# A change to a kernel

A Trainium2 kernel in raw Bass. Each change is traced through the code before it is run; then its result is given, and at the end why.

## The inputs

From the reference program:

~~~python
kernel_name = 'mk_lm_tower_d4_tok_ids256_r4_b9722d'
~~~

The reference program's inputs, by name, type and shape:

~~~text
x: int32 [4, 512]
mask_BSS_b0_1: bool [4, 512, 512]
fside_BSS_rel_dist: float32 [4, 512, 512]
L0_tok_atom_embed: float32 [100, 64]
L0_tok_neighbor_embed: float32 [100, 64]
L0_tok_w_rd: float32 [64]
L0_tok_w1: float32 [128, 64]
L0_tok_b1: float32 [64]
L0_tok_gamma: float32 [64]
L0_tok_beta: float32 [64]
L0_tok_w2: float32 [64, 64]
L0_tok_b2: float32 [64]
L0_attn_Wks: float32 [8, 64, 32]
L0_attn_Wqs: float32 [8, 64, 32]
L0_attn_Wvs: float32 [8, 64, 64]
L0_attn_Wo: float32 [8, 64, 64]
L0_ffn_gate_w: float32 [64, 16]
L0_ffn_gate_b: float32 [16]
L0_ffn_w1: float32 [16, 64, 128]
L0_ffn_b1: float32 [16, 128]
L0_ffn_w2: float32 [16, 128, 64]
L0_ffn_b2: float32 [16, 64]
L0_ffn_gamma: float32 [64]
L0_ffn_beta: float32 [64]
L1_attn_Wq: float32 [64, 64]
L1_attn_Wk: float32 [64, 64]
L1_attn_Wv: float32 [64, 64]
L1_ffn_W_gat: float32 [64, 16]
L1_ffn_att_src: float32 [4, 4]
L1_ffn_att_dst: float32 [4, 4]
L1_ffn_b_gat: float32 [16]
L1_ffn_ln_gamma: float32 [16]
L1_ffn_ln_beta: float32 [16]
L1_ffn_W1: float32 [4, 64, 128]
L1_ffn_b1: float32 [4, 128]
L1_ffn_W2: float32 [4, 128, 64]
L1_ffn_b2: float32 [4, 64]
L1_ffn_edge_index: int32 [2, 262144]
L2_attn_W_qkv: float32 [192, 64]
L2_attn_b_qkv: float32 [192]
L2_attn_kln_w: float32 [16, 1, 4]
L2_attn_kln_b: float32 [16, 1, 4]
L2_attn_vln_w: float32 [16, 1, 4]
L2_attn_vln_b: float32 [16, 1, 4]
L2_attn_W_proj: float32 [64, 64]
L2_attn_b_proj: float32 [64]
L2_ffn_router_w: float32 [8, 64]
L2_ffn_w1: float32 [8, 64, 64]
L2_ffn_b1: float32 [8, 64]
L2_ffn_w2: float32 [8, 64, 64]
L2_ffn_b2: float32 [8, 64]
L3_attn_Q: float32 [8, 32, 64]
L3_attn_K: float32 [8, 32, 64]
L3_attn_VO: float32 [8, 64, 64]
L3_ffn_ln1_w: float32 [64]
L3_ffn_ln2_w: float32 [64]
L3_ffn_wq: float32 [64, 64]
L3_ffn_wk: float32 [32, 64]
L3_ffn_wv: float32 [32, 64]
L3_ffn_wo: float32 [64, 64]
L3_ffn_router_w: float32 [8, 64]
L3_ffn_w1: float32 [8, 170, 64]
L3_ffn_w2: float32 [8, 64, 170]
L3_ffn_w3: float32 [8, 170, 64]
~~~

## The kernel

This version passes the check below. Parts that the changes do not touch are left out, as marked.

~~~python
from contextlib import ExitStack, contextmanager, nullcontext
import numpy as np
import concourse.bass as bass
from concourse import mybir
F32 = mybir.dt.float32
BF16 = mybir.dt.bfloat16
I32 = mybir.dt.int32
F8 = mybir.dt.float8e5
U8 = mybir.dt.uint8
U32 = mybir.dt.uint32
ALU = mybir.AluOpType
ACT = mybir.ActivationFunctionType
AX = mybir.AxisListType
P = 128
B, S, D = 4, 512, 64
NT = B * S // P
TB = S // P
# ... lines 18 to 23 left out
class Signal:
    def __init__(self, ctx, nc, name):
        self.sem = ctx.enter_context(nc.semaphore(name))
        self.count = 0
# ... lines 28 to 39 left out
CONSTS = {"ident": 128, "twin": 64, "pick": 16, "drop": 64, "last": 1, "lower": 128, "causal": 128, "iota": 128, "col": 1, "heads": 64, "cos": 512, "sin": 512, "hi": 16, "bins": 32, "own": 32, "eps": 2}
def constants():
# ... lines 42 to 48 left out
    at["ident"][:] = np.eye(P)
# ... lines 50 to 76 left out
def _program(nc, T, out, ctx):
# ... lines 78 to 85 left out
    PS = ctx.enter_context(nc.psum_tensor("PS", [P, 8, 512], F32))
    PSh = PS[:].rearrange("p b n -> p (b n)").bitcast(BF16).rearrange("p (b n) -> p b n", b=8)
    @contextmanager
    def stage(pe=0, act=0, dve=0, pool=0, trips=1):
        per = lambda n: n if trips > 1 else 0
        marks = [(tensor_done, pe), (scalar_done, act), (vector_done, dve), (pool_done, pool)]
        with nc.Block() as block:
            made = []
            def tally(signal, n, i=0):
                t = Tally(signal, signal.count, per(n), i)
# ... lines 96 to 100 left out
        for s, n in marks:
            assert any(t.k for t, _ in made if t.s is s) == bool(n), s.sem
            for t, _ in made:
                assert t.s is not s or t.k in (0, n), (s.sem.name, t.k, n)
            s.count += n * trips
# ... lines 106 to 123 left out
    for group, a, end in ((last_weights, 0, KEYS), (late_weights, KEYS, KEYS + EDGE)):
        for n in group:
            rows, cols = T["w_" + n].shape
            W["w_" + n] = late[0:rows, a:a + cols]
# ... lines 128 to 134 left out
    ident = C["ident"]
    def flat(t):
        return t[:].rearrange("p a b -> p (a b)")
    def transposed(src, dst, width=D):
        with stage(pe=NT, act=4) as (block, tallies):
            @block.tensor
            def _(eng):
                pe, _, _, _ = tallies()
                for t in range(NT):
                    cols = slice((t % 4) * P, (t % 4 + 1) * P)
                    if width == 2 * D:
                        nc.tensor.matmul(PS[0:D, t // 4, cols], src[:, t, :], ident, start=True, stop=True)
                        nc.tensor.matmul(PS[D:2 * D, t // 4, cols], src[:, t, :], ident, start=True, stop=True, skip_group_check=True).then_inc(pe.up(), 1)
                    else:
                        nc.tensor.transpose(PS[0:width, t // 4, cols], src[:, t, :], ident).then_inc(pe.up(), 1)
            @block.scalar
            def _(eng):
                pe, act, _, _ = tallies()
                for c in range(4):
                    eng.wait_ge(tensor_done.sem, pe.at(4 * c + 4))
                    nc.scalar.copy(dst[:, c * 512:(c + 1) * 512], PS[0:width, c, :]).then_inc(act.up(), 1)
    def normalised(src, dst, eps=LN_EPS, center=True, gamma=None, beta=None, turned=None, act_fn=None, eps_out=None):
# ... lines 157 to 189 left out
        if turned is not None:
            transposed(dst, turned, turned.shape[0])
# ... lines 192 to 223 left out
    def part(at, shape, dt=F32, rows=P):
        words = int(np.prod(shape)) * (1 if dt == U8 else 4) // 4
        v = arena[0:rows, at:at + words]
# ... lines 227 to 269 left out
    def softmax_attention(nh, G, batch, project, vo_src, vo_of, values, dst, scale, ones=1.0, causal=False, rope=None):
# ... lines 271 to 295 left out
        bank = lambda u: 2 * (number[u] % 3)
        base = {x: x.count for x in (vo_turned, vo_ready, xo_ready, proj_done, roped, qk_ready, rows_done, max_done, split_done, max_turned, max_ready, cols_done,
# ... lines 298 to 314 left out
        with nc.Block() as block:
            @block.tensor
            def _(eng):
# ... lines 318 to 330 left out
                def rows(s):
# ... lines 332 to 397 left out
                for s in range(TB):
                    rows(s)
                maxima(0)
                if TB < U:
                    rows(TB)
                eng.wait_ge(vo_ready.sem, at(vo_ready, 2))
                eng.wait_ge(xo_ready.sem, at(xo_ready, 3))
                for s in range(U + 1):
# ... lines 406 to 416 left out
                    if s + ahead < U:
                        rows(s + ahead)
# ... lines 419 to 428 left out
            def _(eng):
                def qk(g):
# ... lines 431 to 434 left out
                    nc.scalar.copy(QT[:, g % 3, :], PS[:, a, :]).then_inc(qk_ready.sem, 1)
                    nc.scalar.copy(KT[:, g % 3, :], PS[:, a + 1, :]).then_inc(qk_ready.sem, 1)
                def maxima(g):
                    eng.wait_ge(max_turned.sem, at(max_turned, g))
                    nc.scalar.copy(MT[:, g % 2, :], PSh[:, bank(("T", g, 0)), 0:S]).then_inc(max_ready.sem, 1)
                def contexts(g):
                    for p in range(NPAIR):
                        eng.wait_ge(mixed.sem, at(mixed, g * NPAIR + p))
                        nc.scalar.copy(CT[:, p, :], PS[:, 6 + p, :]).then_inc(ctx_ready.sem, 1)
# ... lines 444 to 573 left out
        for signal, k in ((vo_turned, 1), (vo_ready, 3), (xo_ready, 4), (proj_done, G * PU), (roped, 2 * PU * G if rope else 0), (qk_ready, 2 * G), (rows_done, U * NPAIR),
# ... lines 575 to 577 left out
            signal.count += k
# ... lines 579 to 582 left out
    turned = Signal(ctx, nc, "keys_turned")
# ... lines 584 to 589 left out
    def linear_attention(G, batch, project, vo_src, vo_of, values, dst, eps):
# ... lines 591 to 608 left out
        bank = lambda u: 2 * (number[u] % 3)
        base = {x: x.count for x in (vo_turned, vo_ready, xo_ready, proj_done, elu_part, qk_ready, diag_done, masked, turned, keys_ready, state_done, state_ready,
# ... lines 611 to 625 left out
        with nc.Block() as block:
# ... lines 627 to 631 left out
            def _(eng):
# ... lines 633 to 656 left out
                def turn(g):
                    a = slot(("T", g, 0))
                    for c in range(TB - 1):
                        ins = nc.tensor.transpose(PS[:, a, chunk(c)], KT[:, g % 3, chunk(c)], ident)
                    ins.then_inc(turned.sem, 1)
# ... lines 662 to 720 left out
            def _(eng):
# ... lines 722 to 733 left out
                for g in range(G):
                    a = bank(("T", g, 0))
                    eng.wait_ge(turned.sem, at(turned, g))
                    nc.scalar.copy(KK[:], PS[:, a, 0:(TB - 1) * P].rearrange("p (c n) -> p c n", n=P)).then_inc(keys_ready.sem, 1)
                    eng.wait_ge(state_done.sem, at(state_done, g))
                    nc.scalar.copy(SS[:], PS[:, a + 1, 0:(TB - 1) * D].rearrange("p (c n) -> p c n", n=D)).then_inc(state_ready.sem, 1)
                    if g + 2 < G:
                        elu(g + 2)
                    for p in range(2):
                        eng.wait_ge(mixed.sem, at(mixed, 2 * g + p))
                        nc.scalar.copy(CT[:, p, :], PS[:, 6 + p, :]).then_inc(ctx_ready.sem, 1)
# ... lines 745 to 809 left out
        for signal, k in ((vo_turned, 1), (vo_ready, 3), (xo_ready, 2), (proj_done, G), (elu_part, 4 * G), (qk_ready, 2 * G), (diag_done, 2 * G), (masked, 2 * G), (turned, G),
                          (keys_ready, G), (state_done, G), (state_ready, G), (mixed, 2 * G), (ctx_ready, 2 * G), (heads_out, 2 * G), (norm_step, 4 * G),
                          (heads_normed, 2 * G), (heads_added, 4 * G - 4), (last_added, 4)):
            signal.count += k
    def weight_products(pairs, dst, split):
        with stage(pe=1, act=1) as (block, tallies):
# ... lines 816 to 822 left out
            def _(eng):
                pe, act, _, _ = tallies()
                eng.wait_ge(tensor_done.sem, pe.at(1))
                nc.scalar.copy(dst[:, 0:len(pairs) * D], PS[0:D, 0, 0:len(pairs) * D]).then_inc(act.up(), 1)
# ... lines 827 to 851 left out
    def experts(E, T, rows, w1, w2, act_fn, gate, base, dst, b1=None, w3=None, b2=None, store=False, aside=None, block=None, entered=None, between=None):
        tiles = [(b, i) for b in range(B) for i in range(T)]
        U = len(tiles)
        u0, g0, d0, t0 = up_done.count, gates_done.count, down_done.count, turned_done.count
        h0, m0, k0, c0, a0 = hidden_done.count, mixed_done.count, gated_done.count, out_copied.count, out_added.count
# ... lines 857 to 864 left out
        with nullcontext(block) as block:
# ... lines 866 to 879 left out
            def _(eng):
                def up(n):
# ... lines 882 to 887 left out
                    ins = nc.tensor.matmul(PS[0:rows, up_bank(n), :], w1(i)[r], XT2[r, b * S:(b + 1) * S], start=True, stop=True)
                    if w3:
                        ins = nc.tensor.matmul(PS[0:rows, w3_bank(n), :], w3(i)[r], XT2[r, b * S:(b + 1) * S], start=True, stop=True)
# ... lines 891 to 903 left out
                def down(n):
# ... lines 905 to 917 left out
                    nc.tensor.matmul(PS[half(i), out_bank(b), :], w2(i), HG[0:rows, n % 4, :],
# ... lines 919 to 940 left out
            def _(eng):
                for n in range(U + LAG):
                    if n == RU:
                        entered["gates_out"]()
                    if n < U:
# ... lines 946 to 953 left out
                        nc.scalar.activation(HA[0:rows, n % 3, :], PS[0:rows, up_bank(n), :], act_fn, bias=bias).then_inc(hidden_done.sem, 1)
                    if n >= 3 and n - 3 < U and tiles[n - 3][1] == T - 1:
                        b = tiles[n - 3][0]
                        eng.wait_ge(down_done.sem, d0 + (b + 1) * T)
                        if b >= 2:
                            eng.wait_ge(turned_done.sem, t0 + b - 1)
                        nc.scalar.copy(OT[:, b % 2, :], PS[:, out_bank(b), :]).then_inc(out_copied.sem, 1)
            @block.vector
            def _(eng):
                for n in range(U + LAG + 2):
                    if n < U:
                        eng.wait_ge(hidden_done.sem, h0 + n + 1)
                        if w3:
                            ha = HA[0:rows, n % 3, :]
                            if n >= 2:
                                eng.wait_ge(gated_done.sem, k0 + n - 1)
                            nc.vector.tensor_tensor(HM[0:rows, n % 2, :], ha, PS[0:rows, w3_bank(n), :], ALU.mult).then_inc(mixed_done.sem, 1)
                            eng.wait_ge(mixed_done.sem, m0 + n + 1)
                            ha = HM[0:rows, n % 2, :]
                        else:
                            ha = HA[0:rows, n % 3, :]
                        eng.wait_ge(gates_done.sem, g0 + n + 1)
                        if n >= 4:
                            eng.wait_ge(down_done.sem, d0 + n - 3)
                        nc.vector.tensor_tensor(HG[0:rows, n % 4, :], ha, PS[0:rows, gate_bank(n), :], ALU.mult).then_inc(gated_done.sem, 1)
# ... lines 979 to 982 left out
                    if LAG + 1 <= n < U + LAG + 1 and tiles[n - LAG - 1][1] == T - 1:
                        b = tiles[n - LAG - 1][0]
                        y = slice(b * TB, (b + 1) * TB)
                        eng.wait_ge(turned_done.sem, t0 + b + 1)
                        nc.vector.tensor_tensor(dst[:, y, :], PS[:, out_bank(b), 0:TB * D].rearrange("p (t d) -> p t d", d=D), base[:, y, :], ALU.add).then_inc(out_added.sem, 1)
                eng.wait_ge(out_added.sem, a0 + B)
        for signal, k in ((up_done, U), (gates_done, U), (down_done, U), (turned_done, B), (hidden_done, U), (mixed_done, U if w3 else 0),
                          (gated_done, U), (out_copied, B), (out_added, B)):
            signal.count += k
# ... lines 992 to 1039 left out
    def features(w, srcs_T, dst, scale=None, bias=None):
        rows = dst.shape[0]
        with stage(pe=4, act=4) as (block, tallies):
            @block.tensor
            def _(eng):
                pe, _, _, _ = tallies()
                for c in range(4):
                    terms = w(c) if callable(w) else [(w, srcs_T[:, c * S:(c + 1) * S])]
                    for j, (l, r) in enumerate(terms):
                        ins = nc.tensor.matmul(PS[0:rows, c, :], l, r, start=(j == 0), stop=(j == len(terms) - 1))
                    ins.then_inc(pe.up(), 1)
            @block.scalar
            def _(eng):
                pe, act, _, _ = tallies()
                for c in range(4):
                    eng.wait_ge(tensor_done.sem, pe.at(c + 1))
                    nc.scalar.activation(dst[:, c * S:(c + 1) * S], PS[0:rows, c, :], ACT.Identity,
# ... lines 1057 to 1061 left out
    ids = part(14336, [N], I32, rows=ATOMS)
# ... lines 1063 to 1067 left out
    MV = sb("MV", [D, 8 * D])
# ... lines 1069 to 1071 left out
    NF = XT
# ... lines 1073 to 1146 left out
    def opening():
        with nc.Block() as block:
# ... lines 1149 to 1161 left out
            def _(eng):
                v = nc.gpsimd
                eng.wait_ge(first_in.sem, 16 * (2 + len(FIRST)))
                v.tensor_copy(identh[:], ident).then_inc(made.sem, 1)
                v.tensor_scalar(notident[:], ident, -1.0, 1.0, ALU.mult, ALU.add).then_inc(made.sem, 1)
# ... lines 1167 to 1278 left out
            def _(eng):
# ... lines 1280 to 1307 left out
                def turn(t):
# ... lines 1309 to 1312 left out
                    ins = nc.tensor.transpose(PS[0:D, t // TB, (t % TB) * P:(t % TB + 1) * P], X[:, t, :], ident)
# ... lines 1314 to 1325 left out
                for c in range(4):
                    nc.tensor.matmul(PS[0:D, c, :], w("atom_embed"), OH[:, c * S:(c + 1) * S], start=True, stop=True).then_inc(embedded.sem, 1)
                for t in range(NT):
                    ins = nc.tensor.matmul(PS[:, 4 + t // 8, (t % 8) * D:(t % 8 + 1) * D], OH[:, t * P:(t + 1) * P], w("neighbor_embed"), start=True, stop=True)
                    if t % 8 == 7:
                        ins.then_inc(near_done.sem, 1)
                bin_chunk(0)
                for b in range(B):
                    for j in range(TB):
                        near_sum(b, j)
                    bin_chunk(1 + b)
                for t in range(8):
                    joint(t)
                bin_chunk(5)
                for t in range(8, NT):
                    joint(t)
                for k in range(6, 10):
                    bin_chunk(k)
                for c in range(2):
                    for t in range(8):
                        turn(8 * c + t)
                    bin_chunk(10 + c)
                for c in range(2):
                    for t in range(8):
                        token(8 * c + t)
                    bin_chunk(12 + c)
                for k in range(14, NCH):
                    bin_chunk(k)
            @block.scalar
            def _(eng):
                eng.dma_start(ids[:], T["ids"].partition_broadcast(ATOMS)).then_inc(first_in.sem, 16)
                for n in FIRST:
                    eng.dma_start(W[n][:], held(n)).then_inc(first_in.sem, 16)
                for c in range(4):
                    eng.wait_ge(embedded.sem, c + 1)
                    nc.scalar.copy(ET[:, c * S:(c + 1) * S], PS[0:D, c, :]).then_inc(embed_out.sem, 1)
                for c in range(2):
                    eng.wait_ge(near_done.sem, c + 1)
                    nc.scalar.copy(NB[:, c * 8:(c + 1) * 8, :], PS[:, 4 + c, :].rearrange("p (t n) -> p t n", n=D)).then_inc(near_out.sem, 1)
                eng.wait_ge(keyed.sem, 5)
                def bins_out(m):
                    eng.wait_ge(binned.sem, 2 * m + 2)
                    for e in range(4):
                        own = slice(32 * e, 32 * e + 32)
                        nc.scalar.copy(counted_sets[own, 4 * m:4 * m + 4], PS[own, 6 + m % 2, :].rearrange("p (g n) -> p g n", n=P)[:, :, own]).then_inc(binned_out.sem, 1)
                for b in range(B):
                    eng.wait_ge(near_summed.sem, b + 1)
                    nc.scalar.activation(NF[:, b * S:(b + 1) * S], PS[0:D, b, :], ACT.Identity, bias=0.0, scale=w("w_rd")).then_inc(near_copied.sem, 1)
                    if b % 2 == 0:
                        bins_out(b // 2)
                bins_out(2)
                eng.wait_ge(spread_out.sem, 6)
                nc.scalar.activation(st[:, 3, :], st[:, 2, :], ACT.Sqrt).then_inc(rooted.sem, 1)
                bins_out(3)
                eng.wait_ge(spread_out.sem, 10)
                nc.scalar.activation(X[:], X[:], ACT.Silu).then_inc(lit.sem, 1)
                for c in range(4):
                    eng.wait_ge(lit_turned.sem, c + 1)
                    nc.scalar.copy(XT[:, c * S:(c + 1) * S], PS[0:D, c, :]).then_inc(lit_copied.sem, 1)
                    if c == 1:
                        bins_out(4)
                for m in range(5, SETS):
                    bins_out(m)
                eng.wait_ge(binned_out.sem, 4 * SETS)
    opening()
    picked = lambda e, n: pickh[:, e:e + 1].to_broadcast([P, n])
    one_gate = lambda e: [(slice(0, P), picked(e, P))]
    norm_steps = [Signal(ctx, nc, "norm_steps_q%d" % q) for q in range(4)]
    norm_roots = [Signal(ctx, nc, "norm_squares_and_roots_q%d" % q) for q in range(4)]
    gate_steps = [Signal(ctx, nc, "gate_steps_h%d" % h) for h in range(2)]
    gate_exps = [Signal(ctx, nc, "gate_exps_h%d" % h) for h in range(2)]
    weights_scaled = Signal(ctx, nc, "weights_scaled")
    table_set = Signal(ctx, nc, "table_set")
    idle = sb("idle", [P, 2])
    products_done = Signal(ctx, nc, "products_done")
# ... lines 1401 to 1406 stand in the diff
    gates_copied = Signal(ctx, nc, "even_gates_copied")
    gates_cast = Signal(ctx, nc, "odd_gates_copied")
    class Norm:
        def __init__(self, src, dst, eps=LN_EPS, center=True, gamma=None, beta=None, plus=None):
            self.src, self.dst, self.eps, self.center, self.gamma, self.beta, self.plus = src, dst, eps, center, gamma, beta, plus
            self.done = (5 if center else 3) + (gamma is not None) + (beta is not None)
            self.steps = self.done + (plus is not None)
    def entry(norms=(), turned=None, proj=(), gates=None, products=None, scales=(), late=False, aside=None, block=None, then=None, beside=None):
        quarter = lambda q: slice(q * TB, (q + 1) * TB)
        first = [sum(m.steps for m in norms[:i]) for i in range(len(norms))]
        NS = sum(m.steps for m in norms)
# ... lines 1418 to 1424 stand in the diff
        ready = first[-1] + norms[-1].done if norms else 0
        when = [{}, {}]
        single = len(proj) == 1
        bank = lambda j, h: 4 + 2 * (h if single else j)
        column = lambda t: t % 8 // 2 if single else t // 2
        with (nc.Block() if block is None else nullcontext(block)) as block:
            if aside is not None:
                @block.gpsimd
                def _(eng):
                    aside(eng)
            if late:
                @block.sync
                def _(eng):
                    eng.wait_ge(late_in.sem, 16 * len(LATE))
            @block.vector
            def _(eng):
                v = nc.vector
                def norm(m, i, q):
                    own, tq = norm_steps[q], quarter(q)
                    base = nv[q] + first[norms.index(m)]
                    root = na[q] + 2 * norms.index(m)
                    x = m.src[:, tq]
                    if i or base > nv[q]:
                        eng.wait_ge(own.sem, base + i)
                    k = i if m.center else i + 2
                    if k == 0:
                        v.reduce_sum(st[:, 0, tq], x, axis=AX.X).then_inc(own.sem, 1)
                    elif k == 1:
                        v.scalar_tensor_tensor(out=tA[:, tq], in0=bc(st[:, 0, tq], 2, D), scalar=-1.0 / D, in1=x, op0=ALU.mult, op1=ALU.add).then_inc(own.sem, 1)
                    elif k == 2:
                        eng.wait_ge(norm_roots[q].sem, root + 1)
                        v.reduce_sum(st[:, 2, tq], tB[:, tq], axis=AX.X).then_inc(own.sem, 1)
                    elif k == 3:
                        eng.wait_ge(norm_roots[q].sem, root + 2)
                        v.reciprocal(st[:, 3, tq], st[:, 3, tq]).then_inc(own.sem, 1)
                    elif k == 4:
                        v.tensor_tensor(m.dst[:, tq], tA[:, tq] if m.center else x, bc(st[:, 3, tq], 2, D), ALU.mult).then_inc(own.sem, 1)
                    elif k == 5 and m.gamma is not None:
                        v.tensor_tensor(m.dst[:, tq], m.dst[:, tq], bc(m.gamma, 1, TB), ALU.mult).then_inc(own.sem, 1)
                    elif k == 6 and m.beta is not None:
                        v.tensor_tensor(m.dst[:, tq], m.dst[:, tq], bc(m.beta, 1, TB), ALU.add).then_inc(own.sem, 1)
                    else:
                        s, l, r = m.plus
                        v.tensor_tensor(s[:, tq], l[:, tq], r[:, tq], ALU.add).then_inc(own.sem, 1)
                def projection(h):
                    eng.wait_ge(quarter_projected.sem, q0 + (2 * h + 2 if single else 4))
                    for j, (_, width, dst, bias) in enumerate(proj):
                        c, b = column(8 * h), bank(j, h)
                        p = PS[:, b:b + 2, c * width:(c + 4) * width].rearrange("p r (t n) -> p t r n", n=width)
                        d = dst[:, 8 * h:8 * h + 8].rearrange("p (t r) n -> p t r n", r=2)
                        if bias is None:
                            v.tensor_copy(d, p).then_inc(projection_out.sem, 1)
                        else:
                            v.tensor_tensor(d, p, bc(bc(bias, 1, 2), 1, 4), ALU.add).then_inc(projection_out.sem, 1)
                for w_, by in scales:
                    v.tensor_scalar(w_, w_, by, None, ALU.mult).then_inc(weights_scaled.sem, 1)
                for k in range(NS + 3):
                    for q in reversed(range(4)):
                        if 0 <= k - q < NS:
                            n = max(i for i in range(len(norms)) if first[i] <= k - q)
                            norm(norms[n], k - q - first[n], q)
                if products is not None and products[2] is not None:
# ... lines 1487 to 1492 stand in the diff
                    if proj:
                        for h in range(2):
                            projection(h)
                    return
                E, eps = gates
                W_ = max(E, 8)
                EX = tB[:, :, 0:E]
                half = lambda h: slice(8 * h, 8 * h + 8)
                count = list(gv)
                def did(h, ins):
                    ins.then_inc(gate_steps[h].sem, 1)
                    count[h] += 1
                    return count[h]
                def after(h, n):
                    eng.wait_ge(gate_steps[h].sem, n)
                def tops(h):
                    a = half(h)
                    if proj:
                        eng.wait_ge(projection_out.sem, o0 + len(proj) * (h + 1))
                    if E < 8:
                        after(h, did(h, v.memset(L16[:, a, E:8], -3.0e38)))
                    for t in range(8 * h, 8 * h + 8):
                        topped = did(h, v.max(top[:, t, :], L16[:, t, 0:W_]))
                    after(h, topped)
                    for t in range(8 * h, 8 * h + 8):
                        found = did(h, v.max_index(pos[:, t, :], top[:, t, :], L16[:, t, 0:W_]))
                    when[h]["apart"] = did(h, v.tensor_tensor(g2[:, 0, a], top[:, a, 1], top[:, a, 0], ALU.subtract))
                    if eps is not None:
                        when[h]["rest"] = did(h, v.tensor_tensor(EX[:, a], L16[:, a, 0:E], bc(top[:, a, 0], 2, E), ALU.subtract))
                    after(h, found)
                    placed = did(h, v.tensor_copy(posf[:, a], pos[:, a, 0:2]))
                    after(h, placed)
                    when[h]["first"] = did(h, v.tensor_tensor(G16[:, a, 0:E], bc(C["hi"][:, 0:E], 1, 8), bc(posf[:, a, 0], 2, E), ALU.is_equal))
                    when[h]["second"] = did(h, v.tensor_tensor(M16[:, a, 0:E], bc(C["hi"][:, 0:E], 1, 8), bc(posf[:, a, 1], 2, E), ALU.is_equal))
                def chain(h, i):
                    a = half(h)
                    g, m = G16[:, a, 0:E], M16[:, a, 0:E]
                    term = lambda k: G3[:, a, 16 * k:16 * k + E]
                    if i == 0:
                        if eps is not None:
                            eng.wait_ge(gate_exps[h].sem, ga[h] + 2)
                            when[h]["sum"] = did(h, v.reduce_sum(g2[:, 3, a], EX[:, a], axis=AX.X))
                    elif i == 1:
                        if eps is not None:
                            after(h, when[h]["sum"])
                            when[h]["sum"] = did(h, v.scalar_tensor_tensor(out=g2[:, 2, a], in0=g2[:, 3, a], scalar=eps, in1=g2[:, 1, a], op0=ALU.mult, op1=ALU.add))
                    elif i == 2:
                        if eps is not None:
                            after(h, when[h]["sum"])
                            when[h]["total"] = did(h, v.tensor_scalar(g2[:, 2, a], g2[:, 2, a], 1.0, None, ALU.add))
                        else:
                            eng.wait_ge(gate_exps[h].sem, ga[h] + 1)
                            when[h]["total"] = did(h, v.tensor_scalar(g2[:, 2, a], g2[:, 1, a], 1.0, None, ALU.add))
                    elif i == 3:
                        after(h, when[h]["total"])
                        when[h]["gate1"] = did(h, v.reciprocal(g2[:, 2, a], g2[:, 2, a]))
                    elif i == 4:
                        after(h, when[h]["gate1"])
                        when[h]["gate2"] = did(h, v.tensor_tensor(g2[:, 3, a], g2[:, 1, a], g2[:, 2, a], ALU.mult))
                        after(h, when[h]["first"])
                        when[h]["first"] = did(h, v.tensor_tensor(g, g, bc(g2[:, 2, a], 2, E), ALU.mult))
                    elif i == 5:
                        after(h, when[h]["gate2"])
                        after(h, when[h]["second"])
                        when[h]["second"] = did(h, v.tensor_tensor(m, m, bc(g2[:, 3, a], 2, E), ALU.mult))
                    elif i == 6:
                        after(h, when[h]["second"])
                        when[h]["both"] = did(h, v.tensor_tensor(g, g, m, ALU.add))
                    elif i in (7, 9, 11):
                        after(h, when[h]["both"])
                        when[h]["term"] = did(h, v.tensor_copy(term((i - 7) // 2), g))
                    else:
                        after(h, when[h]["term"])
                        when[h]["both"] = did(h, v.tensor_tensor(g, g, term((i - 8) // 2), ALU.subtract))
                for h in range(2):
                    if proj:
                        projection(h)
                    tops(h)
                for i in range(13):
                    for h in (0, 1):
                        if 0 <= i - h < 12:
                            chain(h, i - h)
                for h in range(2):
                    gate_steps[h].count = count[h]
                def gates_out(q):
                    eng.wait_ge(quarter_gates.sem, y0 + q + 1)
                    v.tensor_copy(GT2[:, q * S:(q + 1) * S], PS[:, 4 + q, :]).then_inc(gates_cast.sem, 1)
                gates_out(1)
                then["last_gates_out"] = lambda: gates_out(3)
            @block.scalar
            def _(eng):
                if norms:
                    nc.scalar.activation(idle[:, 0:1], C["eps"][:, 0:1], ACT.Sqrt).then_inc(table_set.sem, 1)
                for k in range(NS + 3):
                    for q in reversed(range(4)):
                        if not 0 <= k - q < NS:
                            continue
                        n = max(i for i in range(len(norms)) if first[i] <= k - q)
                        m, i, tq = norms[n], k - q - first[n], quarter(q)
                        energy = 2 if m.center else 0
                        if i == energy:
                            if m.center or n:
                                eng.wait_ge(norm_steps[q].sem, nv[q] + first[n] + i)
                            nc.scalar.activation(tB[:, tq], tA[:, tq] if m.center else m.src[:, tq], ACT.Square).then_inc(norm_roots[q].sem, 1)
                        if i == energy + 1:
                            eng.wait_ge(norm_steps[q].sem, nv[q] + first[n] + i)
                            nc.scalar.activation(st[:, 3, tq], st[:, 2, tq], ACT.Sqrt, bias=C["eps"][:, 0:1] if m.eps == LN_EPS else C["eps"][:, 1:2], scale=1.0 / D).then_inc(norm_roots[q].sem, 1)
                if products is not None:
                    eng.wait_ge(products_done.sem, p0 + 1)
                    nc.scalar.copy(products[1][:, 0:len(products[0]) * D], PS[0:D, 7, 0:len(products[0]) * D]).then_inc(products_copied.sem, 1)
                if gates is not None:
                    nc.scalar.activation(idle[:, 1:2], C["eps"][:, 0:1], ACT.Exp).then_inc(table_set.sem, 1)
# ... lines 1605 to 1611 stand in the diff
                    a = slice(8 * h, 8 * h + 8)
                    eng.wait_ge(gate_steps[h].sem, when[h]["apart"])
                    nc.scalar.activation(g2[:, 1, a], g2[:, 0, a], ACT.Exp).then_inc(gate_exps[h].sem, 1)
                    if gates[1] is not None:
                        eng.wait_ge(gate_steps[h].sem, when[h]["rest"])
                        nc.scalar.activation(tB[:, a, 0:gates[0]], tB[:, a, 0:gates[0]], ACT.Exp).then_inc(gate_exps[h].sem, 1)
                def gates_out():
                    for q in (0, 2):
                        eng.wait_ge(quarter_gates.sem, y0 + q + 1)
                        nc.scalar.copy(GT2[:, q * S:(q + 1) * S], PS[:, 4 + q, :]).then_inc(gates_copied.sem, 1)
                then["gates_out"] = gates_out
            @block.tensor
            def _(eng):
# ... lines 1625 to 1635 stand in the diff
                            ins = nc.tensor.matmul(PS[:, bank(j, t // 8) + t % 2, column(t) * width:(column(t) + 1) * width], turned[r, t * P:(t + 1) * P], w_[r], start=True, stop=True, skip_group_check=True)
                    ins.then_inc(quarter_projected.sem, 1)
                def dense(n):
                    for _ in range(n):
                        nc.tensor.matmul(PS[:, 6, :], identh[:], bc(identh[:], 1, TB), start=True, stop=True, skip_group_check=True)
                if norms:
                    dense(5 if len(norms) > 1 and norms[0].plus is not None else 4)
                if products is not None:
                    for n, (l, r) in enumerate(products[0]):
                        ins = nc.tensor.matmul(PS[0:D, 7, n * D:(n + 1) * D], l, r, start=True, stop=True)
                    ins.then_inc(products_done.sem, 1)
                long = len(norms) > 1 and norms[0].plus is not None
                for k in range(1, ready):
                    eng.wait_ge(norm_steps[0].sem, nv[0] + k)
                    dense(5 if long and k < ready - 1 else 3 if products is not None and not gates and len(norms) == 1 and k < ready - 1 else 1 if k == ready - 1 else 2)
                for q in range(5):
                    if turned is not None and q < 4:
                        turn(q)
                    if proj and q >= 1:
                        project(q - 1)
                if gates is None:
# ... lines 1657 to 1662 stand in the diff
                    eng.wait_ge(late_in.sem, 16 * len(LATE))
                def turn_gates():
                    for k in (20, 14, 8):
                        eng.wait_ge(gate_steps[0].sem, gate_steps[0].count - k)
                        dense(2)
                    for h in range(2):
                        eng.wait_ge(gate_steps[h].sem, gate_steps[h].count)
                        for q in (2 * h, 2 * h + 1):
                            for t in range(q * TB, (q + 1) * TB):
                                for r in range(2):
                                    ins = nc.tensor.matmul(PS[r * D:(r + 1) * D, 4 + q, (t - q * TB) * P:(t - q * TB + 1) * P], G3[:, t, :], identh[:], start=True, stop=True, skip_group_check=bool(r))
                            ins.then_inc(quarter_gates.sem, 1)
                then["turn_gates"], then["quarter_copied"] = turn_gates, z0
        for q in range(4):
            norm_steps[q].count += NS
            norm_roots[q].count += 2 * len(norms)
# ... lines 1679 to 1685 stand in the diff
        entry([Norm(H, X)], turned=XT2[:], products=([(w("a0_wvT")[:, h * D:(h + 1) * D], w("a0_wo")[:, h * D:(h + 1) * D]) for h in range(8)], MV, None))
        def project(g, k, j):
            b, n = divmod(g, 2)
            return [(slice(0, P), w("a0_wqk")[j * D:(j + 1) * D, n * P:(n + 1) * P], XT2[j * D:(j + 1) * D, b * S:(b + 1) * S])]
        linear_attention(2 * B, lambda g, j: g // 2, project, MV[:], lambda g, p: 2 * (g % 2) + p, X, H, 1e-9)
    def l0_ffn():
        then = {}
        with nc.Block() as block:
            entry([Norm(H, X)], turned=XT2[:], proj=[(w("f0_gate"), 16, L16, row("f0_gate_b"))], gates=(16, None), late=True, block=block, then=then)
            experts(16, 16, P, lambda e: w("f0_w1")[:, e // 2 * P:(e // 2 + 1) * P], lambda e: w("f0_w2")[:, e * D:(e + 1) * D],
                    ACT.Relu, one_gate, X, Y, b1=lambda e: w("f0_b1")[:, e:e + 1], b2=b2h[:, 0], aside=bins_folded, between=keys_drawn, block=block, entered=then)
    def l1_attn():
        entry([Norm(Y, X, gamma=row("f0_gamma"), beta=row("f0_beta"), plus=(H, H, X)), Norm(H, X)], turned=XT2[:])
        def project(g, k, j):
            return [(slice(r * D, (r + 1) * D), w("a1_w" + "qk"[j])[r * D:(r + 1) * D], XT2[r * D:(r + 1) * D, (2 * g + r) * S:(2 * g + r + 1) * S]) for r in range(2)]
        softmax_attention(2, B // 2, lambda g, j: 2 * g + j, project, w("a1_wv"), lambda g, p: 0, X, H, 1.0, ones=float(D) ** 0.5)
    C4 = 4
    HV, SV = 16, 20
    LAG = 4
    AHEAD = 8
    srclo, srchi, dstlo, dsthi = (part(6144 + k * (COLS // 2), [COLS // 2]).bitcast(BF16) for k in range(4))
    OHs = part(0, [2, C4, P // 2]).bitcast(BF16)
    OHd = part(512, [4, C4, P])
    OHsT = part(2560, [2, C4, P // 2]).bitcast(BF16)
    OHdT = part(3072, [2, C4, P // 2]).bitcast(BF16)
    spread = part(3584, [2, C4, 16, SV])
    assert 3584 + 2 * C4 * 16 * SV <= 6144 and 6144 + 2 * COLS <= 12800 and 12800 + COLS <= 15360
    tBf = tB[:].rearrange("p a b -> p (a b)")
    sm = [tBf[:, 256 + 16 * k:272 + 16 * k].rearrange("p (c h) -> p c h", c=C4) for k in range(6)]
    hatt = tBf[:, 384:448].rearrange("p (c v) -> p c v", c=C4)
    masks = sb("masks", [P, 4, C4, 2, 16], BF16)
    masksT = sb("masksT", [P, 2, P], BF16)
    away = sb("away", [P, 16 * (HV + 4)], BF16)
    vals = sb("vals", [P, 2, C4, SV])
    tabS = sb("tabS", [P, 3, HV, NT], BF16)
    tabD = sb("tabD", [P, 3, 4, NT], BF16)
    hn = sb("hn", [P, NT, 16])
    anode = sb("anode", [P, 2, NT, 4])
    peakT = sb("peakT", [8, 16])
    peakB = sb("peakB", [P, 8])
    trips = sb("trips", [P, 1], I32)
    agg = sb("agg", [P, NT, SV])
    sg = sb("sg", [P, 4, NT, 4])
    sl = sb("sl", [P, 2, NT, 4])
    ones8 = sb("ones8", [8, P])
    lone = sb("lone", [P, HV])
    lone_att = sb("lone_att", [P, 4])
    best = sb("best", [P, 8])
    spare = sb("spare", [P, 8])
    sm_rest = sb("sm_rest", [P, 4])
    whole = sb("whole", [P, 4 * C4], I32)
    parts_i = sb("parts_i", [P, 4, 4 * C4], I32)
    split = Signal(ctx, nc, "keys_split")
    g_tensor = Signal(ctx, nc, "graph_tensor_done")
    g_scalar = Signal(ctx, nc, "graph_scalar_done")
    g_vector = Signal(ctx, nc, "graph_vector_done")
    g_pool = Signal(ctx, nc, "graph_pool_done")
    def leaky(v, out, x):
        return v.scalar_tensor_tensor(out=out, in0=x, scalar=0.2, in1=x, op0=ALU.mult, op1=ALU.max)
    def vector_steps(steps, waits={}):
        with stage(dve=len(steps)) as (block, tallies):
            @block.vector
            def _(eng):
                _, _, dve, _ = tallies()
                for f in steps:
                    f(nc.vector).then_inc(dve.up(), 1)
                    eng.wait_ge(vector_done.sem, dve.at(dve.k))
    zeros_made = Signal(ctx, nc, "zeros_made")
    last_exps = Signal(ctx, nc, "last_exps")
    last_spread = Signal(ctx, nc, "last_spread")
    share_steps = Signal(ctx, nc, "share_steps")
    feature_steps = Signal(ctx, nc, "feature_steps")
    feature_root = Signal(ctx, nc, "feature_root")
    first_hots = Signal(ctx, nc, "first_one_hots")
    def graph_nodes():
        h4 = lambda: R[:, :, 0:16].rearrange("p t (h e) -> p t h e", e=4)
# ... lines 1762 to 1787 left out
    def graph_lone():
        with stage(pe=2, dve=3) as (block, tallies):
            @block.tensor
            def _(eng):
# ... lines 1792 to 1795 left out
                for b in range(2):
                    ins = nc.tensor.matmul(PS[b * D:(b + 1) * D, 5, 0:NT], bins[:], C["bins"][:, b * NT:(b + 1) * NT], start=True, stop=True, skip_group_check=bool(b))
# ... lines 1798 to 1834 left out
    def graph_peaks():
        vector_steps([lambda v: v.reduce_max(peak[:, 0:4], anode[:, 0].rearrange("p t h -> p h t"), axis=AX.X),
                      lambda v: v.memset(ones8[:], 1.0)])
        with stage(pe=2, dve=4) as (block, tallies):
            @block.tensor
            def _(eng):
                pe, _, dve, _ = tallies()
                nc.tensor.transpose(PS[0:6, 5, 0:P], peak[:, 0:6], ident).then_inc(pe.up(), 1)
# ... lines 1843 to 1845 left out
            def _(eng):
# ... lines 1847 to 1850 left out
                nc.vector.tensor_scalar(peakT[0:6, 8:14], ident[0:6, 0:6], peakT[0:6, 0:1], None, ALU.mult).then_inc(dve.up(), 1)
# ... lines 1852 to 1931 left out
    def graph_sums():
# ... lines 1933 to 1937 left out
        with nc.Block() as block:
            @block.tensor
            def _(eng):
                def f(i):
                    for s in range(4):
# ... lines 1943 to 1949 left out
                        for c in range(C4):
                            ins = nc.tensor.transpose(PS[:, 6, c * P:(c + 1) * P], OHd[:, s, c], ident)
# ... lines 1952 to 1964 left out
                        for c in range(C4):
                            rows = slice(32 * c, 32 * c + 32)
                            ins = nc.tensor.matmul(PS[:, c, 0:16 * (HV + 4)], masksT[rows, s % 2, :], away[rows], start=False, stop=True, skip_group_check=True)
# ... lines 1968 to 1970 left out
            def _(eng):
                def f(i):
                    for s in range(4):
                        eng.wait_ge(g_tensor.sem, at(i, s, 0, 1, PS_))
                        nc.scalar.copy(masksT[:, s % 2], PSh[:, 5, C4 * P:(C4 + 1) * P]).then_inc(g_scalar.sem, 1)
                        nc.scalar.copy(OHsT[:, s % 2], PSh[:, 5, 0:C4 * P].rearrange("p (c n) -> p c n", n=P)).then_inc(g_scalar.sem, 1)
                        nc.scalar.copy(OHdT[:, s % 2], PS[:, 6, :].rearrange("p (c n) -> p c n", n=P)).then_inc(g_scalar.sem, 1)
# ... lines 1978 to 2030 left out
    def graph_end():
# ... lines 2032 to 2038 left out
        with nc.Block() as block:
# ... lines 2040 to 2045 left out
            def _(eng):
                def turns(t):
# ... lines 2048 to 2053 left out
                    for c in range(C4):
                        ins = nc.tensor.transpose(PS[:, 6, c * P:(c + 1) * P], sOHd[:, t % 4, c], ident)
# ... lines 2056 to 2064 left out
                def values(t):
# ... lines 2066 to 2073 left out
                    for c in range(C4):
                        rows = slice(32 * c, 32 * c + 32)
                        ins = nc.tensor.matmul(PS[:, c, 0:16 * (HV + 4)], masksT[rows, t % 2, :], away[rows], start=False, stop=True, skip_group_check=True)
# ... lines 2077 to 2093 left out
            def _(eng):
                for t in range(STEPS):
                    eng.wait_ge(hots_turned.sem, t + 1)
                    nc.scalar.copy(masksT[:, t % 2], PSh[:, 5, C4 * P:(C4 + 1) * P]).then_inc(hots_copied.sem, 1)
                    nc.scalar.copy(OHsT[:, t % 2], PSh[:, 5, 0:C4 * P].rearrange("p (c n) -> p c n", n=P)).then_inc(hots_copied.sem, 1)
                    nc.scalar.copy(OHdT[:, t % 2], PS[:, 6, :].rearrange("p (c n) -> p c n", n=P)).then_inc(hots_copied.sem, 1)
# ... lines 2100 to 2215 left out
        table_set.count += 1
    def l1_ffn():
        entry([Norm(H, X)], turned=XT2[:], proj=[(w("g_w"), 16, hn, None)], aside=graph_zeros, beside=first_edges)
# ... lines 2219 to 2271 left out
    def l2_attn():
        entry([Norm(H, X)], turned=XT2[:], aside=kv_weights)
# ... lines 2274 to 2278 left out
        with nc.Block() as block:
# ... lines 2280 to 2333 left out
            def _(eng):
# ... lines 2335 to 2348 left out
                for q in range(B):
                    eng.wait_ge(mix_done.sem, q + 1)
                    nc.scalar.copy(MB[:, q, :], PS[0:D, 2 * q, D:2 * D]).then_inc(mix_out.sem, 1)
# ... lines 2352 to 2415 left out
        table_set.count += 1
    def l2_ffn():
        then = {}
        with nc.Block() as block:
            entry([Norm(H, X, plus=(H, H, X))], turned=XT2[:], proj=[(w("f2_router"), 8, L16[:, :, 0:8], None)], gates=(8, None), block=block, then=then)
            experts(8, 4, P, lambda g: w("f2_w1")[:, g // 2 * P:(g // 2 + 1) * P], lambda g: w("f2_w2")[:, g * D:(g + 1) * D],
                    ACT.Gelu, lambda g: [(slice(j * D, (j + 1) * D), picked(2 * g + j, D)) for j in range(2)], H, H, b1=lambda g: w("f2_b1")[:, g:g + 1], b2=b2h[:, 2], block=block, entered=then)
    def l3_attn():
        entry([Norm(H, X)], turned=XT2[:])
# ... lines 2425 to 2428 left out
    def l3_ffn():
        entry([Norm(H, X), Norm(X, R, eps=1e-6, center=False)], turned=XT2[:],
              products=([(w("f3_wv")[:, (h // 2) * D:(h // 2 + 1) * D], w("f3_wo")[:, h * D:(h + 1) * D]) for h in range(4)], MV, w("f3_ln1")[0:D]),
# ... lines 2432 to 2437 left out
        with nc.Block() as block:
            entry([Norm(X, R, eps=1e-6, center=False, gamma=row("f3_ln2"), plus=(Y, H, X))], turned=XT2[:],
                  proj=[(w("f3_router"), 8, L16[:, :, 0:8], None)], gates=(8, 1e-9), block=block, then=then)
            F = 114
# ... lines 2442 to 2451 left out
def laid_out(i):
# ... lines 2453 to 2503 left out
    NF, F = 12, 114
    rows = lambda a: np.pad(a.reshape(-1, D), ((0, NF * F - 8 * 170), (0, 0))).reshape(NF, F, D)
    W["f3_w1"], W["f3_w3"] = (halves(rows(g("L3_ffn_" + n)).transpose(0, 2, 1)) for n in ("w1", "w3"))
    W["f3_w2"] = ex(rows(g("L3_ffn_w2").transpose(0, 2, 1)))
# ... lines 2508 to 2519 left out
def kernel(**inputs):
# ... lines 2521 to 2524 left out
    T = {n: nc.dram_tensor("in_" + n, list(a.shape), mybir.dt.from_np(a.dtype), kind="ExternalInput").ap() for n, a in arrays.items()}
# ... lines 2526 to 2529 left out
~~~

## The check

Each version is built for the chip and then run in the instruction-level simulator with its race detector on. The run must end, and the outputs must be finite and agree with the reference within bounds. A version can fail by a data race, a semaphore race, a deadlock, NaN or inf, wrong values, a read of memory that it has not written, or a refusal by the build. The simulator fills memory that was never written with NaN and refuses most reads of bytes that still belong to an earlier tile.

## Change 1, to the kernel above

~~~diff
--- before.py
+++ after.py
@@ -1401,6 +1401,7 @@
     products_copied = Signal(ctx, nc, "products_copied")
     tiles_turned = Signal(ctx, nc, "tiles_turned")
     turned_copied = Signal(ctx, nc, "turned_copied")
+    turned_cast = Signal(ctx, nc, "second_half_copied")
     quarter_projected = Signal(ctx, nc, "quarter_projected")
     projection_out = Signal(ctx, nc, "projection_out")
     quarter_gates = Signal(ctx, nc, "quarter_gates_turned")
@@ -1418,7 +1419,7 @@
         nv, na = [s.count for s in norm_steps], [s.count for s in norm_roots]
         gv, ga = [s.count for s in gate_steps], [s.count for s in gate_exps]
         p0, c0 = products_done.count, products_copied.count
-        t0, x0, q0, o0 = tiles_turned.count, turned_copied.count, quarter_projected.count, projection_out.count
+        t0, x0, d0, q0, o0 = tiles_turned.count, turned_copied.count, turned_cast.count, quarter_projected.count, projection_out.count
         y0, z0, w0 = quarter_gates.count, gates_copied.count, weights_scaled.count
         rows = None if turned is None else turned.shape[0]
         out = norms[-1].dst if norms else None
@@ -1487,6 +1488,10 @@
                     eng.wait_ge(products_copied.sem, c0 + 1)
                     d = products[1][:, 0:len(products[0]) * D]
                     v.tensor_scalar(d, d, products[2], None, ALU.mult).then_inc(weights_scaled.sem, 1)
+                if turned is not None and rows > D:
+                    for q in range(4):
+                        eng.wait_ge(tiles_turned.sem, t0 + q + 1)
+                        v.tensor_copy(turned[D:rows, q * S:(q + 1) * S], PS[0:D, q, :]).then_inc(turned_cast.sem, 1)
                 if beside is not None:
                     beside(eng)
                 if gates is None:
@@ -1605,7 +1610,7 @@
                 if turned is not None:
                     for q in range(4):
                         eng.wait_ge(tiles_turned.sem, t0 + q + 1)
-                        nc.scalar.copy(turned[:, q * S:(q + 1) * S], PS[0:rows, q, :]).then_inc(turned_copied.sem, 1)
+                        nc.scalar.copy(turned[0:D, q * S:(q + 1) * S], PS[0:D, q, :]).then_inc(turned_copied.sem, 1)
                 if gates is None:
                     return
                 for h in range(2):
@@ -1625,11 +1630,11 @@
                 def turn(q):
                     eng.wait_ge(norm_steps[q].sem, nv[q] + ready)
                     for t in range(q * TB, (q + 1) * TB):
-                        for r in range(rows // D):
-                            ins = nc.tensor.matmul(PS[r * D:(r + 1) * D, q, (t - q * TB) * P:(t - q * TB + 1) * P], out[:, t, :], ident, start=True, stop=True, skip_group_check=bool(r))
+                        ins = nc.tensor.matmul(PS[0:D, q, (t - q * TB) * P:(t - q * TB + 1) * P], out[:, t, :], ident, start=True, stop=True)
                     ins.then_inc(tiles_turned.sem, 1)
                 def project(q):
                     eng.wait_ge(turned_copied.sem, x0 + q + 1)
+                    eng.wait_ge(turned_cast.sem, d0 + q + 1)
                     for t in range(q * TB, (q + 1) * TB):
                         for j, (w_, width, _, _) in enumerate(proj):
                             r = slice((t % 2) * D, (t % 2 + 1) * D)
@@ -1657,6 +1662,7 @@
                     return
                 if turned is not None:
                     eng.wait_ge(turned_copied.sem, x0 + 4)
+                    eng.wait_ge(turned_cast.sem, d0 + 4)
                 if proj:
                     eng.wait_ge(projection_out.sem, o0 + 2 * len(proj))
                 if late:
@@ -1679,7 +1685,7 @@
         for h in range(2):
             gate_exps[h].count += 0 if gates is None else 1 + (gates[1] is not None)
         for signal, k in ((weights_scaled, len(scales) + (products is not None and products[2] is not None)), (products_done, int(products is not None)),
-                          (products_copied, int(products is not None)), (tiles_turned, 4 if turned is not None else 0), (turned_copied, 4 if turned is not None else 0),
+                          (products_copied, int(products is not None)), (tiles_turned, 4 if turned is not None else 0), (turned_copied, 4 if turned is not None else 0), (turned_cast, 4 if turned is not None and rows > D else 0),
                           (table_set, bool(norms) + (gates is not None)), (quarter_projected, 4 if proj else 0), (projection_out, 2 * len(proj)), (quarter_gates, 4 if gates else 0), (gates_copied, 2 if gates else 0), (gates_cast, 2 if gates else 0)):
             signal.count += k
     def l0_attn():
~~~

### Trace

1. The hunks in order.
- Hunk 1 adds the semaphore `turned_cast`.
- Hunk 2 records its base `d0` beside `t0, x0, q0, o0`.
- Hunk 3 adds four Vector copies from `PS[0:D, q, :]` (banks 0 to 3, partitions 0-63) into `turned[D:rows, q*S:(q+1)*S]`.
- Hunk 4 narrows the Scalar copy to `turned[0:D, ...]` from `PS[0:D, q, :]`.
- Hunk 5 removes the second matmul per tile, which wrote `PS[64:128, q, ...]`, and adds a wait on `turned_cast` in `project`.
- Hunk 6 adds a wait on `d0 + 4` before the gate phase.
- Hunk 7 adds 4 to `turned_cast.count` when `rows > D`.

2. Shapes and producers. With D = 64 and TB = 4, `turn(q)` runs t = 4q to 4q+3, each writing 128 columns of `PS[0:64, q, ...]`. Columns 0:128, 128:256, 256:384 and 384:512 fill the 512-word bank. `out[:, t, :]` is [128, 64] and `ident` is [128, 128], so each product is [64, 128], as before. All four have `start=True` on disjoint columns and nothing accumulates across them, so cleared written-bits cost nothing. The last one carries `ins.then_inc(tiles_turned.sem, 1)`; the Trainium skill's TensorE page says that matmuls complete in program order, so value t0+q+1 covers all four. No reader of `PS[64:128, q]` remains: both copies name partitions 0:D.

3. Does every byte of `turned` still get a writer? Scalar writes rows 0:64 and Vector rows 64:128, for q = 0 (columns 0:512), q = 1 and so on up to q = 3 (1536:2048). The values in the two halves were equal before, being two products of the same operands, and are equal now. The upper copy reads from start partition 0 and writes to start partition 64. Both are quadrant starts, it has one tensor input, and Vector may read PSUM. The hold rule keeps separate read and write quadrants and only one input is present, so the hang clause for two SBUF inputs does not apply.

4. Could the added wait in `project` be unmeetable? It asks d0+q+1 unconditionally, while the Vector copies need `rows > D`. The printed entries pass `turned=XT2[:]`, and `project` slices rows `(t % 2) * D`, up to 128, as does the attention code `XT2[r * D:(r + 1) * D, ...]` for r = 1. With 128 rows the copies run, so the counts match.

5. Is there a cycle between Vector and TensorE? In order, Vector does the norm steps, the optional products step, the four copies, then `beside` or `projection`. The copy for q = 0 needs `turn(0)`, which needs only `norm_steps[0]` at `nv[0] + ready`, already issued by Vector. TensorE runs turn(0), turn(1), project(0), turn(2), project(1), turn(3), project(2), project(3). project(0) needs `turned_cast` at d0+1, which follows turn(0). turn(3) needs nothing from `projection`, and `projection(0)` comes only after the copies. The products step waits for `products_copied`, which Scalar posts before its own turned copies, from matmuls issued before `turn`. No cycle exists.

6. Semaphore totals. Four increments by Vector alone, read as d0+1 to d0+4, then `count += 4`. An entry with no gates returns from the tensor body without the hunk 6 wait, but there `entry` opens its own block, and the following stage starts after it. For gates in a shared block, `eng.wait_ge(turned_cast.sem, d0 + 4)` holds TensorE back before the expert matmuls read XT2 and reuse banks 0 to 3. Those waits cover the reuse.

7. Do the two new readers of one bank run at once? Scalar has
`eng.wait_ge(tiles_turned.sem, t0 + q + 1)` then `nc.scalar.copy(turned[0:D, ...], PS[0:D, q, :])`.
Vector has
`eng.wait_ge(tiles_turned.sem, t0 + q + 1)` then `v.tensor_copy(turned[D:rows, ...], PS[0:D, q, :])`.
For q = 0 both are released by the same increment to t0+1. Both read bank 0, partitions 0-63, which is quadrants 0 and 1. Scalar never waits on `turned_cast`, and Vector waits on no `turned_copied` before its copy. Nothing puts one read before the other.

8. Does being read against read make that harmless? As a data dependency, yes: the values do not change. As a bank access, no: the Trainium skill's PSUM page states that two engines on the same bank and quadrant at once raise `PSUM_COLLISION`, ScalarE read with VectorE read included, and that colliding readers mostly get wrong data. Bank 1 at q = 1 repeats the pairing at t0+2, and bank 3 at q = 3 at t0+4. If one engine lags by a whole quarter on some schedule, the accesses may miss each other, but no semaphore ensures it.

9. Does the version before have this pairing in `entry`? There only Scalar reads banks 0 to 3. The gate copies split by bank: Vector takes `PS[:, 4 + 1, :]` and `PS[:, 4 + 3, :]`, Scalar q = 0 and 2. `projection` reads banks 4 to 7 on Vector while Scalar reads 0 to 3. So the shared-bank pairing is new with this change. Before it, the second matmul also kept a full 128-partition result that one engine could drain.

10. Remaining places. `turned_cast` adds one semaphore; the total cannot be formed from the printed lines. The next entry's `turn` rewrites bank q only after the block or the hunk 6 wait, so no write meets a late Vector read.

11. Weighing. Data flow, counts and progress all close. The open fault is the unordered Scalar and Vector reads of bank q, quadrants 0 and 1, first possible in the first entry (`l0_attn`, q = 0) because one increment frees both engines. The forecast is a PSUM bank conflict. The remaining doubt is whether the check counts two reads as one.

Verdict before the run: it fails with a data race (chance of passing: 36 in 100).

### Result

The version failed with a data race.

~~~text
PsumBankConflict: PSUM bank conflict (core 0): Activation READ(PS) and the earlier DVE READ(PS) both use PSUM bank 0, partitions 0-31, and nothing orders them: the earlier instruction is DVE instruction #260 and engine Activation is only synchronized with DVE instructions through #254.
Prior Instruction I-1242 : DVE TensorCopy wait:S[tiles_turned]>=1 out=[dt.float32@XT2_set+131072:[[2048, 64], [1, 512]]] in=[dt.float32@PS_set:[[4096, 64], [1, 512]]]  update:S[second_half_copied]++1
Current Instruction I-1271 : ACT TensorCopy wait:S[tiles_turned]>=1 out=[dt.float32@XT2_set:[[2048, 64], [1, 512]]] in=[dt.float32@PS_set:[[4096, 64], [1, 512]]]  update:S[turned_copied]++1
~~~

## Trying a fix

Step 7 found this: I-1242, the DVE copy (#260), and I-1271, the Activation copy, read bank 0 after `tiles_turned`>=1, while Activation is synchronized only through DVE #254. Making Vector wait for `turned_copied` at x0 + q + 1 orders every pair and keeps both copies.

~~~diff
--- before.py
+++ after.py
@@ -1492,4 +1492,5 @@
                     for q in range(4):
                         eng.wait_ge(tiles_turned.sem, t0 + q + 1)
+                        eng.wait_ge(turned_copied.sem, x0 + q + 1)
                         v.tensor_copy(turned[D:rows, q * S:(q + 1) * S], PS[0:D, q, :]).then_inc(turned_cast.sem, 1)
                 if beside is not None:
~~~

Each Vector read of bank q now follows Scalar's completed read, while Scalar may go on to bank q+1. No cycle arises: Scalar's copy of a quarter needs norm steps, products, turns and, where `project` stands between the turns, copies of earlier quarters, and all of these precede Vector's copy of the same quarter. Counts are unchanged, as the wait adds no increment, and a later `turned_copied` increment comes from Scalar in order. TensorE already waits on both signals before reuse in a shared block. The doubt left is an access in an unprinted line, such as in `first_edges`. Chance of passing: 90 in 100.

The patched version passed the check.

The pass confirms that the added wait orders the two reads of each bank and that no deadlock follows; the patched version was not run on a chip. It cures the fault and keeps both half-width copies and the removal of the second matmul. It gives up the overlap of the two reads of one bank; Scalar may still read bank q+1 while Vector reads bank q. The printed lines show no second place to mend.

## Why change 1 failed

The deciding rule comes from the Trainium skill's PSUM page: two engines may not touch one bank and quadrant unordered, two reads included. Before the change, a single engine, Scalar, drained banks 0 to 3 in `entry`.

A chip would meet the fault too when the reads overlap: that page reports the error as measured, with mostly wrong data for the readers. The failing version was not run on a chip.

The trace in hindsight. The forecast before the change's run was right. Step 7 decided it, by noting that both copies are released by one increment; step 8 supplied the read-with-read rule, and both hold.
Step 10 holds as well: without gates the hunk 6 wait is not reached, but there `entry` opens its own block, and the block's end comes before the next entry's `turn`.
The first result settles the doubt that step 11 left, whether two reads count as a conflict: they do. It also confirms `XT2` with 128 rows, the upper half starting at offset 131072 = 64 x 2048. The pass of the patched version bears out the order that it adds.

To carry over. When a change splits one engine's PSUM drain between Scalar and Vector, check whether both read the same bank and quadrant with no wait that orders one read after the other; one shared signal that frees both does not order them, and two unordered reads conflict as much as a read and a write.
